# A change to a kernel

A Trainium2 kernel in raw Bass. Each change is traced through the code before it is run; then its result is given, and at the end why.

## The inputs

From the reference program:

~~~python
kernel_name = 'mk_xattn_ffn_d2_seqx_r4_d69b72'
~~~

The reference program's inputs, by name, type and shape:

~~~text
x: float32 [2, 512, 1024]
ctx_4096: float32 [2, 1024, 1024]
mask_SxS2_bk0: bool [512, 1024]
L0_xattn_w_q: float32 [1024, 1024]
L0_xattn_w_k: float32 [256, 1024]
L0_xattn_w_v: float32 [256, 1024]
L0_xattn_w_out: float32 [1024, 1024]
L0_ffn_W_base: float32 [1024, 1024]
L0_ffn_b_base: float32 [1024]
L0_ffn_enc0: float32 [32, 1024]
L0_ffn_enc1: float32 [8, 1024]
L0_ffn_coefs0: float32 [3, 1024, 32]
L0_ffn_coefs1: float32 [3, 1024, 8]
L0_ffn_mask0: bool [3, 1024, 32]
L0_ffn_mask1: bool [3, 1024, 8]
L1_xattn_x1_scale: float32 [1]
L1_xattn_x1_zp: float32 [1]
L1_xattn_x2_scale: float32 [1]
L1_xattn_x2_zp: float32 [1]
L1_ffn_W_res: float32 [16, 1024]
L1_ffn_W_pre: float32 [4, 1024]
L1_ffn_W_post: float32 [4, 1024]
L1_ffn_H_res_base: float32 [4, 4]
L1_ffn_H_pre_base: float32 [4]
L1_ffn_H_post_base: float32 [4]
L1_ffn_gate: float32 [1]
L1_ffn_W_branch: float32 [256, 256]
~~~

## The kernel

This version passes the check below. Parts that the changes do not touch are left out, as marked.

~~~python
from contextlib import ExitStack
import numpy as np
import concourse.bass as bass
import concourse.mybir as mybir
F32 = mybir.dt.float32
F32R = mybir.dt.float32r
BF16 = mybir.dt.bfloat16
U8 = mybir.dt.uint8
ALU = mybir.AluOpType
ACT = mybir.ActivationFunctionType
AX = mybir.AxisListType
ds = bass.ds
P = 128
B, S, D = 2, 512, 1024
S2 = 1024
TOK = B * S
NT = TOK // P
KT = D // P
HEADS, GROUPS, DH = 32, 8, 32
HPG = HEADS // GROUPS
BG = B * GROUPS
KVT = GROUPS * DH // P
QT = S // P
NK = S2 // P
HALF = 512
# ... lines 26 to 32 left out
STREAMS, CH = 4, 256
# ... lines 34 to 45 left out
class Handover:
    def __init__(self, nc, right, stack):
# ... lines 48 to 54 left out
        self.mk8 = self.XS[:, NT - 1, :].bitcast(U8).rearrange("p (t k) -> p t k", t=QT)
# ... lines 56 to 60 left out
    def store_last(self, sp, KHd, KLd):
        rows, cols = slice((B * KVT - 1) * P, B * KVT * P), slice(HALF, S2)
        sp.dma_start(KHd[rows, cols], self.oh[:, 1, :].bitcast(F32)).then_inc(self.stored[1], 16)
        sp.dma_start(KLd[rows, cols], self.ol[:, 1, :].bitcast(F32)).then_inc(self.stored[1], 16)
# ... lines 65 to 74 left out
def stage_a(nc, ident, hand, x, ctx_in, ctxT, mask, w_q, w_k, w_v, quant, QHd, QLd, KHd, KLd, Vd, Q2d):
    with ExitStack() as stack:
# ... lines 77 to 169 left out
        def _(sp):
# ... lines 171 to 194 left out
            def store(m):
                sp.wait_ge(mm_free, m + 1 + 4)
                src, r = weights(m // 2)
                if src is w_q:
                    row = slice(r * P + m % 2 * (GROUPS * P), r * P + m % 2 * (GROUPS * P) + P)
                    hi_dst, lo_dst = (d.rearrange("a r q -> (a r) q")[row, :] for d in (QHd, QLd))
                else:
                    b = int(m >= M_K1)
                    rows = slice(b * GROUPS * DH + r * P, b * GROUPS * DH + (r + 1) * P)
                    cols = slice(m % 2 * HALF, (m % 2 + 1) * HALF)
                    hi_dst, lo_dst = KHd[rows, cols], KLd[rows, cols]
                sp.dma_start(hi_dst, oh[:, m % 2, :].bitcast(F32)).then_inc(stored[m % 2], 16)
                sp.dma_start(lo_dst, ol[:, m % 2, :].bitcast(F32)).then_inc(stored[m % 2], 16)
# ... lines 208 to 225 left out
            for m in range(2):
                store(m)
            load_w(4)
            for m in range(2, 4):
                store(m)
# ... lines 231 to 239 left out
            for t in range(KT):
# ... lines 241 to 244 left out
                store(M_Q + 2 * t)
                store_q2(t)
                store(M_Q + 2 * t + 1)
# ... lines 248 to 256 left out
            for c in range(KT, 2 * KT):
# ... lines 258 to 260 left out
                if m == M_LAST + 1:
                    store(M_LAST)
                store_q2(c)
                if m < M_V1:
                    store(m)
# ... lines 266 to 574 left out
class LastUnit:
# ... lines 576 to 588 left out
    def weigh(self, pe, kts):
        UQ = 2 * P
        pe.wait_ge(self.kept[kts[0] // (NK // 2)], BG * QT * HPG)
# ... lines 592 to 597 left out
    def spread(self, pe, ident):
        pe.wait_ge(self.rec_ready, 2 * BG)
        pe.wait_ge(self.O_kept, BG)
        for qt in range(QT):
# ... lines 602 to 609 left out
    def spread_out(self, pool, u):
        n = QT * HPG
# ... lines 612 to 621 left out
    def store(self, sp, AOd):
        sp.wait_ge(self.AO_ready, BG)
        sp.dma_start(AOd[BG - 1], self.AOs[:, 1, :]).then_inc(self.stored[1], 16)
    def wait_stores(self, engine):
        engine.wait_ge(self.stored[0], 16 * (BG // 2))
        engine.wait_ge(self.stored[1], 16 * (BG // 2) + 16)
def stage_b(nc, ident, hand, QHd, QLd, KHd, KLd, Vd, AOd, early, start_early_loads, end):
    with ExitStack() as stack:
# ... lines 630 to 633 left out
        STEPS = QT * HPG
# ... lines 635 to 645 left out
        mbias = sb("b_mbias", [P, QT, S2], BF16)
        Qs, Ks, Vs, mk8 = hand.Qs, hand.Ks, hand.Vs, hand.mk8
        wide = hand.oh[:, 0, :].bitcast(F32).rearrange("p (t n) -> p t n", t=QT)
# ... lines 649 to 671 left out
        def _(sp):
            def store(bg, u):
                sp.wait_ge(AO_ready, bg + 1)
                sp.dma_start(AOd[ds(bg, 1)].rearrange("a p q -> p (a q)"), AOs[:, u, :]).then_inc(stored[u], 16)
# ... lines 676 to 681 left out
            with sp.Fori(0, BG // 2 - 1) as it:
                for u in range(2):
# ... lines 684 to 687 left out
                    store(it * 2 + u, u)
# ... lines 689 to 692 left out
            store(BG - 2, 0)
        @block.tensor
        def _(pe):
# ... lines 696 to 717 left out
            def spread_rec(it, u):
                pe.wait_ge(rec_ready, it * 4 + 2 * u)
                pe.wait_ge(O_kept, it * 2 + u)
                for qt in range(QT):
# ... lines 722 to 757 left out
        def _(act):
            def exponentials(it, k, first=False):
                if first and k == 1:
                    act.wait_ge(hand.v_stored, 16 * B)
                if first and k == PR - 1:
                    act.wait_ge(gp_ready, QT - 1)
# ... lines 764 to 852 left out
        def _(pool):
# ... lines 854 to 856 left out
            for qt in range(1, QT):
# ... lines 858 to 862 left out
            pool.wait_ge(gp_ready, QT)
# ... lines 864 to 870 left out
class EarlyLoads:
    def __init__(self, nc, stack, XR):
        self.XR = XR
        self.src = stack.enter_context(nc.sbuf_tensor("c_src", [P, 2, D], F32))
        self.wst = stack.enter_context(nc.sbuf_tensor("c_wst", [P, 2, D], F32))
# ... lines 876 to 878 left out
    def start(self, sp, w_out, W_base):
        for h in range(2):
            ks = slice(h * (KT // 2), (h + 1) * (KT // 2))
            sp.dma_start(self.XR[:, ks, :], w_out[h * (D // 2):(h + 1) * (D // 2), :].rearrange(
# ... lines 883 to 885 left out
    def load_attention(self, sp, AOd, t):
        b, qt = divmod(t, QT)
# ... lines 888 to 890 left out
class QuantLoads:
# ... lines 892 to 897 left out
    def start(self, sp, quant, Q2d):
        for i in range(4):
            sp.dma_start(self.par[:, i:i + 1], quant[i].partition_broadcast(P)).then_inc(self.par_in, 16)
        for b in range(B):
            rows = Q2d[b * S2:(b + 1) * S2, :].rearrange("(k p) n -> p k n", p=P)
            sp.dma_start(self.q2[:, b * NK:(b + 1) * NK, :], rows).then_inc(self.q2_in[b], 16)
class TailLoads:
    NL = STREAMS * STREAMS + 2 * STREAMS
    def __init__(self, nc, stack, at):
# ... lines 907 to 910 left out
        self.wb = sb("e_wb", [P, CH // P, CH], 4 * KB)
# ... lines 912 to 926 left out
class Streams:
    def __init__(self, nc, stack):
# ... lines 929 to 934 left out
        self.XN = nc.alloc_sbuf_tensor_at("XN", [P, NT, D], F32, offset=nc.sbuf_base)
def stage_cd(nc, ident, XR, streams, right, early, late, tail_in, x, W_base, b_base, AOd, quant, Q2d, enc0, enc1, coefs0, coefs1, mask0,
            mask1, fourier, end, sems):
    with ExitStack() as stack:
# ... lines 939 to 944 left out
        rstd, nmr, meansq, rowterm, LG, XN = (streams.rstd, streams.nmr, streams.meansq, streams.rowterm, streams.LG,
                                              streams.XN)
# ... lines 947 to 972 left out
        LG_GROUPS = ((0, QT), (QT, NT - 2), (NT - 2, NT))
# ... lines 974 to 1080 left out
        def slot(t):
            return slice(t % QT * P, (t % QT + 1) * P)
# ... lines 1083 to 1087 left out
        def _(sp):
# ... lines 1089 to 1097 left out
            end.store(sp, AOd)
# ... lines 1099 to 1101 left out
            sp.dma_start(XR[:, 0, :], x[0:P, :]).then_inc(x_in[0], 16)
            sp.dma_start(XR[:, 1:NT, :], x[P:TOK, :].rearrange("(t p) n -> p t n", p=P)).then_inc(x_in[1], 16)
# ... lines 1104 to 1119 left out
            for i in range(1, NT):
                if i - 1 in END:
                    load_base(END[i - 1])
                if i + 3 == QT:
# ... lines 1124 to 1135 left out
        def _(pe):
            def turn(dst_slot, rows, done):
                for k in range(KT):
                    last = pe.transpose(psT[:, dst_slot, k, :], rows[:, k * P:(k + 1) * P], ident[:])
# ... lines 1140 to 1224 left out
            def product_q(t):
# ... lines 1226 to 1230 left out
                for n in range(2):
                    cols = slice(n * HALF, (n + 1) * HALF)
                    for k in range(KT):
                        mm = pe.matmul(psM[:, t % 2, cols], q1T[:, t % 2, k, :], q2[:, t // QT * NK + k, cols],
# ... lines 1235 to 1245 left out
            def turn_x(t):
# ... lines 1247 to 1251 left out
                for k in range(KT):
                    last = pe.transpose(psX(t)[:, k, :], XR[:, t, k * P:(k + 1) * P], ident[:])
                last.then_inc(x_turned, 1)
            def logits(g):
# ... lines 1256 to 1264 left out
                first = a % QT * P
# ... lines 1266 to 1293 left out
            for t in range(NT):
# ... lines 1295 to 1299 left out
                if t == QT + 1:
# ... lines 1301 to 1311 left out
        def _(act):
# ... lines 1313 to 1317 left out
            def norm(t, u, turned_count):
# ... lines 1319 to 1321 left out
                act.activation(src[:, u, :].rearrange("p (a n) -> p a n", a=1), XR[:, ds(t, 1), :], ACT.Identity,
# ... lines 1323 to 1336 left out
            for k in range(KT):
                act.wait_ge(wo_in[k // (KT // 2)], 16)
                act.activation(WOh[:, k, :], XR[:, k, :], ACT.Copy).then_inc(wo_hi, 1)
# ... lines 1340 to 1379 left out
            def scale_y(t):
# ... lines 1381 to 1383 left out
                act.activation(y[:, t % 2, :], XR[:, t, :], ACT.Relu, bias=qbias[:, t:t + 1], scale=qscale[:, t:t + 1]
# ... lines 1385 to 1401 left out
            def keep_x(t):
                act.wait_ge(x_turned, t + 1)
                if t == QT:
                    act.wait_ge(logits_mm, 1)
                rows = slice(0, KT // 2 if t == NT - 1 else KT)
                act.copy(xT[:, rows, slot(t)], psX(t)[:, rows, :]).then_inc(x_kept, 1)
# ... lines 1408 to 1425 left out
            for t in range(NT):
                if 1 < t + 1 < NT:
                    keep_q(t + 1)
                if t == QT + 2:
# ... lines 1430 to 1444 left out
        def _(dve):
# ... lines 1446 to 1467 left out
            def residual(t, u, tiles_before):
                row = XR[:, ds(t, 1), :].rearrange("p a n -> p (a n)")
# ... lines 1470 to 1492 left out
            def add_update(t):
                rows = wst[:, t % 2, :].rearrange("p (k n) -> p k n", k=KT)
                dve.wait_ge(lowrank, t + 1)
                dve.wait_ge(w_in[t % 2], 16 * (t // 2 + 1))
                dve.tensor_tensor(rows, psT[:, 0, :, :], rows, ALU.add).then_inc(w_added, 1)
# ... lines 1498 to 1504 left out
            for k in range(KT):
                lo_part(WOl[:, k, :], XR[:, k, :], WOh[:, k, :], wo_hi, k + 2, wo_split)
# ... lines 1507 to 1568 left out
            def combine(t):
                row = XR[:, t, :]
# ... lines 1571 to 1645 left out
        def _(pool):
# ... lines 1647 to 1652 left out
            with pool.Fori(0, NT) as t:
                row = XR[:, ds(t, 1), :].rearrange("p a n -> p (a n)")
                pool.wait_ge(normed, t + 1)
                pool.tensor_tensor(row, row, wst[:, 0, :], ALU.add).then_inc(biased, 1)
            for t in range(NT):
                pool.wait_ge(scaled, t + 1)
                pool.wait_ge(col_ready, t // QT + 1)
# ... lines 1660 to 1663 left out
                pool.tensor_tensor(XR[:, t, :], XR[:, t, :], colterm[:, t // QT, :], ALU.add).then_inc(corrected, 1)
# ... lines 1665 to 1669 left out
def stage_e(nc, ident, XR, streams, tail, out):
    with ExitStack() as stack:
        def sb(name, shape, dt=F32):
            return stack.enter_context(nc.sbuf_tensor(name, shape, dt))
        def sem(name):
            return stack.enter_context(nc.semaphore(name))
        NL = tail.NL
        NR = STREAMS * STREAMS
        ROUNDS = (7, 21, 21)
        NEAR = 4
        assert 1 + sum(ROUNDS) == SINK_ITERS
        CHAINS = 2
        CHT = CH // P
        wb, base, gt, par_in = tail.wb, tail.base, tail.gt, tail.par_in
        LG, XN, rowterm, rstd, nmr = streams.LG, streams.XN, streams.rowterm, streams.rstd, streams.nmr
        sb("e_below", [P, NT, D])
        TG = P // STREAMS
        QB = 7
        NQ = 2 * NT
        gi = sb("e_gi", [P, STREAMS, STREAMS])
        lift = sb("e_lift", [P, 2])
        soft2 = sb("e_soft2", [P, NT, 2, 2])
        mx = sb("e_mx", [P, NT, 2])
        hp = sb("e_hp", [P, NT, 2 * STREAMS])
        sums = sb("e_sums", [P, 2 * NT + 1])
        hinv = sb("e_hinv", [P, 2 * NT + 1])
        hs = sums[:, 0:2 * NT].rearrange("p (t g n) -> p t g n", g=2, n=1)
        gp = hinv[:, 2 * NT:2 * NT + 1]
        Z = sb("e_Z", [P, NT, STREAMS, STREAMS])
        zx = sb("e_zx", [P, NT, STREAMS])
        zc = sb("e_zc", [P, NT, STREAMS])
        E0 = sb("e_E0", [P, NT, STREAMS, STREAMS])
        M = sb("e_M", [P, NT, STREAMS, STREAMS])
        MT = sb("e_MT", [P, NT, STREAMS, STREAMS])
        T = sb("e_T", [P, NT, STREAMS, STREAMS])
        ra = sb("e_ra", [P, NT, STREAMS])
        cb = sb("e_cb", [P, NT, STREAMS])
        H = sb("e_H", [P, NT, NR])
        xpT = sb("e_xpT", [P, 2, CHT, P])
        yp = sb("e_yp", [P, 2, D])
        dp = sb("e_dp", [P, 2, STREAMS, P])
        XNg = sb("e_XNg", [P, NT, STREAMS, CH])
        block_ident = sb("e_block_ident", [P, TG])
        row_g = sb("e_row_g", [P, STREAMS, NT])
        Hd = sb("e_Hd", [P, NT, STREAMS, STREAMS, TG])
        psT = stack.enter_context(nc.psum_tensor("e_psT", [P, 2, KT, P], F32))
        psP2 = stack.enter_context(nc.psum_tensor("e_psP", [P, 2, HALF], F32))
        psY2 = stack.enter_context(nc.psum_tensor("e_psY", [P, 2, HALF], F32))
        psP = [psP2[:, u, 0:CH].rearrange("p (k n) -> p k n", k=CHT) for u in range(2)]
        psY = psY2[:, 0, 0:CH]
        psT_flat = psT[:].rearrange("p u k n -> p (u k n)")
        psZ = [psT_flat[:, q * HALF:(q + 1) * HALF] for q in range(4)] + [psP2[:, u, :] for u in range(2)] + [psY2[:, 0, :]]
        psH = psY2[:, 1, 0:STREAMS * NT * STREAMS].rearrange("p (g t i) -> p g t i", g=STREAMS, t=NT)
        psR = psY2[:, 1, HALF - STREAMS * NT:HALF].rearrange("p (g t) -> p g t", g=STREAMS)
        assert len(psZ) == QB
        setup = sem("e_setup")
        gate_step = sem("e_gate_step")
        lg = sem("e_lg")
        exps = sem("e_exps")
        soft_step = sem("e_soft_step")
        chain = sem("e_chain")
        sink = sem("e_sink")
        pre_spread = sem("e_pre_spread")
        pre_mm = sem("e_pre_mm")
        pre_kept = sem("e_pre_kept")
        branch = sem("e_branch")
        post_scaled = sem("e_post_scaled")
        post_mm = sem("e_post_mm")
        post_added = sem("e_post_added")
        spread = sem("e_spread")
        streams_in = sem("e_streams_in")
        mixed_pe = sem("e_mixed_pe")
        rows_added = sem("e_rows_added")
        rows_kept = sem("e_rows_kept")
        out_done = sem("e_out_done")
        block = stack.enter_context(nc.Block())
        def group(g):
            return slice(g * TG, (g + 1) * TG)
        def stream(n):
            return slice(n * CH, (n + 1) * CH)
# ... lines 1750 to 1755 stand in the diff
            else:
                engine.wait_ge(rows_added, q + 1 - QB)
        def psD(u):
# ... lines 1759 to 1784 stand in the diff
            def pre_stream(t):
                pe.wait_ge(pre_spread, t + 1)
                if t >= 2:
                    pe.wait_ge(pre_kept, t - 1)
                for k in range(CHT):
                    for n in range(STREAMS):
                        last = pe.matmul(psP[t % 2][:, k, :], XN[:, t, n * CH + k * P:n * CH + (k + 1) * P],
                                         dp[:, t % 2, n, :], start=(n == 0), stop=(n == STREAMS - 1))
                last.then_inc(pre_mm, 1)
            def branch_product(t):
                pe.wait_ge(pre_kept, t + 1)
                if t:
                    pe.wait_ge(post_scaled, t)
                for k in range(CHT):
                    last = pe.matmul(psY, xpT[:, t % 2, k, :], wb[:, k, :], start=(k == 0), stop=(k == CHT - 1))
                last.then_inc(branch, 1)
            def post_sum(t):
                if t >= 2:
                    pe.wait_ge(post_added, t - 1)
                def part(g, rows, first):
                    for i in range(STREAMS):
                        last = pe.matmul(psD(t % 2)[group(i), g * CH:(g + 1) * CH], ident[:, group(g)], rows[:, stream(i)],
                                         start=first, stop=not first)
                    return last
                for g in range(0, STREAMS, 2):
                    part(g, XR[:, t, :], True)
                pe.wait_ge(post_scaled, t + 1)
                for g in range(0, STREAMS, 2):
                    part(g, yp[:, t % 2, :], False)
                    part(g + 1, XR[:, t, :], True)
                    last = part(g + 1, yp[:, t % 2, :], False)
                last.then_inc(post_mm, 1)
            for g in range(STREAMS):
                for i in range(STREAMS):
                    last = pe.matmul(psR[group(i), g, :], ident[:, group(g)], rowterm[:], start=True, stop=True)
            last.then_inc(spread, 1)
            pre_stream(0)
            for t in range(NT):
                branch_product(t)
                if t + 1 < NT:
                    pre_stream(t + 1)
                post_sum(t)
            pe.wait_ge(post_added, NT)
# ... lines 1828 to 1834 stand in the diff
                for n in range(STREAMS):
                    last = pe.matmul(psH[group(n), g, :, :], ident[:, group(g)], by_stream[:, n, :, :], start=True, stop=True)
            last.then_inc(spread, 1)
            for q in range(NQ):
                t, u = divmod(q, 2)
                if u == 0:
                    pe.wait_ge(sink, t + 3)
                if q >= QB:
                    wait_half(pe, q - QB)
                for g in (2 * u, 2 * u + 1):
                    last = pe.matmul(psZ[q % QB][:, g % 2 * CH:(g % 2 + 1) * CH],
                                     Hd[:, t, g, :, :].rearrange("p i r -> p (i r)"), XNg[:, t, g, :],
                                     start=(q >= QB), stop=(q >= QB or g % 2 == 1))
                last.then_inc(mixed_pe, 1)
        @block.scalar
        def _(act):
            act.wait_ge(setup, 2)
            act.wait_ge(lg, 2)
            act.activation(E0[:], Z[:], ACT.Exp, bias=lift[:, 1:2]).then_inc(exps, 1)
            act.wait_ge(lg, 4)
            act.activation(MT[:], T[:].rearrange("p t i j -> p t j i"), ACT.Exp, bias=lift[:, 0:1]).then_inc(exps, 1)
            act.activation(M[:], T[:], ACT.Exp, bias=lift[:, 0:1]).then_inc(exps, 1)
            act.wait_ge(soft_step, 1)
            act.activation(hp[:], LG[:, :, NR:NL], ACT.Exp).then_inc(exps, 1)
            def pre_diagonals(t):
                act.activation(XN[:, t, :], XR[:, t, :], ACT.Identity, bias=nmr[:, t:t + 1], scale=rstd[:, t:t + 1])
                if t >= 2:
                    act.wait_ge(pre_mm, t - 1)
                for n in range(STREAMS):
                    last = act.activation(dp[:, t % 2, n, :], ident[:], ACT.Copy, scale=hp[:, t, n:n + 1])
                last.then_inc(pre_spread, 1)
            def keep_pre(t):
                act.wait_ge(pre_mm, t + 1)
                if t >= 2:
                    act.wait_ge(branch, t - 1)
                act.copy(xpT[:, t % 2, :, :], psP[t % 2]).then_inc(pre_kept, 1)
            def post_scale(t):
                act.wait_ge(branch, t + 1)
                if t >= 2:
                    act.wait_ge(post_mm, t - 1)
                for n in range(STREAMS):
                    last = act.activation(yp[:, t % 2, n * CH:(n + 1) * CH], psY, ACT.Copy,
                                          scale=hp[:, t, STREAMS + n:STREAMS + n + 1])
                last.then_inc(post_scaled, 1)
            def keep_sum(t):
                act.wait_ge(post_mm, t + 1)
                for g in range(STREAMS):
                    cols = slice(g * CH, (g + 1) * CH)
                    last = act.activation(XR[:, t, cols], psD(t % 2)[:, cols], ACT.Identity, bias=row_g[:, g, t:t + 1])
                last.then_inc(post_added, 1)
            act.wait_ge(spread, 1)
            act.copy(row_g[:], psR).then_inc(exps, 1)
            act.wait_ge(exps, 5)
            act.wait_ge(soft_step, 4)
            pre_diagonals(0)
            keep_pre(0)
            pre_diagonals(1)
            for t in range(NT):
                post_scale(t)
                if t + 1 < NT:
                    keep_pre(t + 1)
                if t + 2 < NT:
                    pre_diagonals(t + 2)
                keep_sum(t)
# ... lines 1899 to 1904 stand in the diff
            def over(a, n):
                return a.unsqueeze(a.ndim).to_broadcast(list(a.shape) + [n])
            dve.wait_ge(par_in, 80)
            Zl = LG[:, :, 0:NR].rearrange("p t (i j) -> p t i j", i=STREAMS)
            dve.tensor_reduce(zx[:], Zl, AX.X, ALU.max).then_inc(lg, 1)
            dve.wait_ge(lg, 1)
            dve.tensor_tensor(Z[:], Zl, over(zx[:], STREAMS), ALU.subtract).then_inc(lg, 1)
            dve.wait_ge(lg, 2)
            by_col = "p t i j -> p t j i"
            dve.tensor_reduce(zc[:], Z[:].rearrange(by_col), AX.X, ALU.max).then_inc(lg, 1)
            dve.wait_ge(lg, 3)
            dve.tensor_tensor(T[:], Z[:], zc[:].unsqueeze(2).to_broadcast([P, NT, STREAMS, STREAMS]), ALU.subtract
                              ).then_inc(lg, 1)
            dve.wait_ge(exps, 1)
            dve.tensor_reduce(zx[:], E0[:], AX.X, ALU.add).then_inc(lg, 1)
            dve.wait_ge(lg, 5)
            dve.reciprocal(ra[:], zx[:]).then_inc(lg, 1)
            dve.tensor_reduce(mx[:], LG[:, :, NR:NL].rearrange("p t (g n) -> p t g n", g=2), AX.X, ALU.max
                              ).then_inc(lg, 1)
            dve.tensor_reduce(block_ident[:], ident[:].rearrange("p (n r) -> p r n", n=STREAMS), AX.X, ALU.add
                              ).then_inc(lg, 1)
            dve.wait_ge(lg, 6)
            dve.wait_ge(exps, 3)
            cuts = [NT * c // CHAINS for c in range(CHAINS + 1)]
            groups = [(c, slice(cuts[c], cuts[c + 1])) for c in range(CHAINS)]
            def times(n, axis, factor, out, src):
                for c, g in groups:
                    f = factor[:, g, :].unsqueeze(axis).to_broadcast([P, g.stop - g.start, STREAMS, STREAMS])
                    dve.wait_ge(chain, n + c)
                    dve.tensor_tensor(out[:, g], src[:, g], f, ALU.mult).then_inc(chain, 1)
            def inverse_sum(n, out):
                for c, g in groups:
                    dve.wait_ge(chain, n + c)
                    dve.tensor_reduce(zx[:, g, :], T[:, g], AX.X, ALU.add).then_inc(chain, 1)
                for c, g in groups:
                    dve.wait_ge(chain, n + (CHAINS + c))
                    dve.reciprocal(out[:, g, :], zx[:, g, :]).then_inc(chain, 1)
            def row_step(n):
                times(n, 2, cb, T, M)
                inverse_sum(n + CHAINS, ra)
            def col_step(n):
                times(n, 2, ra, T, MT)
                inverse_sum(n + CHAINS, cb)
            STEP = 3 * CHAINS
            col_step(1)
            def iterations(rounds, n, near=None):
                for i in range(rounds):
                    if near is not None and i == rounds - NEAR:
                        dve.sem_inc(near, 1)
                    row_step(n + i * 2 * STEP)
                    col_step(n + i * 2 * STEP + STEP)
                return n + rounds * 2 * STEP
            n = STEP + 1
            n = iterations(ROUNDS[0], n)
            dve.wait_ge(soft_step, 3)
            dve.wait_ge(gate_step, 1)
            dve.reciprocal(hinv[:], sums[:]).then_inc(lg, 1)
            n = iterations(ROUNDS[1], n)
            times(n, 3, ra, M, M)
            for c, g in groups:
                dve.wait_ge(chain, n + CHAINS + c)
                dve.tensor_scalar(cb[:, g, :], cb[:, g, :], float(np.exp(LIFT)), None, ALU.mult).then_inc(chain, 1)
            times(n + 2 * CHAINS, 2, cb, M, M)
            for c, g in groups:
                dve.wait_ge(chain, n + 3 * CHAINS + c)
                dve.tensor_copy(MT[:, g], M[:, g].rearrange(by_col)).then_inc(chain, 1)
            for c, g in groups:
                dve.wait_ge(chain, n + 4 * CHAINS + c)
                dve.memset(cb[:, g, :], float(np.exp(-LIFT / 2))).then_inc(chain, 1)
            n += 5 * CHAINS
            n = iterations(ROUNDS[2], n, sink)
            times(n, 3, ra, T, M)
            times(n + CHAINS, 2, cb, T, T)
            dve.wait_ge(chain, n + (3 * CHAINS - 1))
            dve.wait_ge(gate_step, 3)
            Hv = H[:]
            Tf = T[:].rearrange("p t i j -> p t (i j)")
            dve.scalar_tensor_tensor(out=Hv, in0=Tf, scalar=gp,
                                     in1=gi[:].rearrange("p i j -> p (i j)").unsqueeze(1).to_broadcast([P, NT, NR]),
                                     op0=ALU.mult, op1=ALU.add).then_inc(sink, 1)
            dve.wait_ge(spread, 2)
            dve.wait_ge(lg, 9)
            for t in range(NT):
                dve.tensor_tensor(Hd[:, t], psH[:, :, t, :].unsqueeze(3).to_broadcast([P, STREAMS, STREAMS, TG]),
                                  block_ident[:].unsqueeze(1).unsqueeze(1).to_broadcast([P, STREAMS, STREAMS, TG]),
# ... lines 1990 to 2035 left out
def program(nc, x, ctx_in, ctxT, mask, w_q, w_k, w_v, w_out, W_base, b_base, enc0, enc1, coefs0, coefs1, mask0, mask1,
# ... lines 2037 to 2045 left out
    with nc.sbuf_tensor("ident", [P, P], F32) as ident, ExitStack() as right, ExitStack() as sems:
        hand = Handover(nc, right, sems)
        stage_a(nc, ident, hand, x, ctx_in, ctxT, mask, w_q, w_k, w_v, quant, QHd, QLd, KHd, KLd, Vd, Q2d)
        with nc.sbuf_tensor("XR", [P, NT, D], F32) as XR, ExitStack() as kept:
            streams = Streams(nc, kept)
            with ExitStack() as stack:
                early = EarlyLoads(nc, stack, XR)
# ... lines 2053 to 2056 left out
                tail = stage_cd(nc, ident, XR, streams, right, early, late,
                                (W_res, W_pre, W_post, H_res_base, H_pre_base, H_post_base, gate, W_branch), x, W_base,
                                b_base, AOd, quant, Q2d, enc0, enc1, coefs0, coefs1, mask0, mask1, fourier, end, sems)
            stage_e(nc, ident, XR, streams, tail, out)
# ... lines 2061 to 2088 left out
~~~

## The check

Each version is built for the chip and then run in the instruction-level simulator with its race detector on. The run must end, and the outputs must be finite and agree with the reference within bounds. A version can fail by a data race, a semaphore race, a deadlock, NaN or inf, wrong values, a read of memory that it has not written, or a refusal by the build. The simulator fills memory that was never written with NaN and refuses most reads of bytes that still belong to an earlier tile.

## Change 1, to the kernel above

~~~diff
--- before.py
+++ after.py
@@ -1750,6 +1750,10 @@
         def kept_half(q):
             t, u = divmod(q, 2)
             return XR[:, t, u * HALF:(u + 1) * HALF]
+        def store(engine, t, tiles, i):
+            rows = out[t * P:(t + tiles) * P, stream(i)].rearrange("(g r) c -> r g c", r=TG)
+            engine.dma_start(rows, XR[group(i), t:t + tiles, :].rearrange("r t (g c) -> r (t g) c", c=CH)
+                             ).then_inc(out_done, 16)
         def wait_half(engine, q):
             if q < QB:
                 engine.wait_ge(rows_kept, q + 1)
@@ -1759,26 +1763,22 @@
             return psT[:, u, :, :].rearrange("p k n -> p (k n)")
         @block.sync
         def _(sp):
-            for t in range(0, NT, 2):
-                sp.wait_ge(pre_spread, t + 2)
+            for t in range(0, NT, QT):
+                sp.wait_ge(pre_spread, t + QT)
                 for n in range(STREAMS):
                     for g in range(STREAMS):
-                        sp.dma_start(XNg[group(n), t:t + 2, g, :], XN[group(g), t:t + 2, stream(n)]
+                        sp.dma_start(XNg[group(n), t:t + QT, g, :], XN[group(g), t:t + QT, stream(n)]
                                      ).then_inc(streams_in, 16)
-            def store(t, g0, gn):
-                rows = out[t * P + g0 * TG:t * P + (g0 + gn) * TG, :]
-                for i in range(STREAMS):
-                    sp.dma_start(rows[:, stream(i)].rearrange("(g r) c -> r g c", g=gn),
-                                 XR[group(i), t, g0 * CH:(g0 + gn) * CH].rearrange("r (g c) -> r g c", g=gn)
-                                 ).then_inc(out_done, 16)
-            for t in range(NT - 1):
-                wait_half(sp, 2 * t)
-                wait_half(sp, 2 * t + 1)
-                store(t, 0, STREAMS)
-            for u in range(2):
-                wait_half(sp, 2 * (NT - 1) + u)
-                store(NT - 1, 2 * u, 2)
-            sp.wait_ge(out_done, 16 * STREAMS * (NT + 1))
+            for t in range(0, NT, 2):
+                both = t < QT
+                if not both:
+                    wait_half(sp, 2 * t + 1)
+                    for i in range(2):
+                        store(sp, t, 1, i)
+                wait_half(sp, 2 * t + 3)
+                for i in range(STREAMS if both else 2):
+                    store(sp, t if both else t + 1, 1 + both, i)
+            sp.wait_ge(out_done, 16 * (2 * STREAMS + STREAMS * QT))
         @block.tensor
         def _(pe):
             pe.wait_ge(par_in, 80)
@@ -1828,7 +1828,7 @@
             pe.wait_ge(sink, 1)
             for q in range(QB):
                 pe.matmul(psZ[q], ident[:], kept_half(q), start=True, stop=False)
-            pe.wait_ge(streams_in, 16 * STREAMS * STREAMS * (NT // 2))
+            pe.wait_ge(streams_in, 16 * STREAMS * STREAMS * (NT // QT))
             pe.wait_ge(sink, 2)
             by_stream = H[:].rearrange("p t (i n) -> p n t i", n=STREAMS)
             for g in range(STREAMS):
@@ -1899,6 +1899,10 @@
             for q in range(QB):
                 act.wait_ge(mixed_pe, q + 1)
                 act.copy(kept_half(q), psZ[q]).then_inc(rows_kept, 1)
+            for t in range(QT, NT):
+                wait_half(act, 2 * t + 1)
+                for i in range(2, STREAMS):
+                    store(act, t, 1, i)
         @block.vector
         def _(dve):
             dve.sem_inc(chain, CHAINS)
~~~

### Trace

1. The diff, hunk by hunk, with NT=8, QT=4, STREAMS=4, CH=256, HALF=512, TG=32, QB=7, NQ=16.
 - Hunk 1 adds `store(engine, t, tiles, i)`: DRAM `out`, SBUF `XR`, semaphore `out_done`.
 - Hunk 2 changes `sp`: the `XNg` loads go from 2-tile to 4-tile pieces (`XN`, `pre_spread`, `streams_in`). The output loop now walks `t` in steps of 2 with fewer `wait_half` calls, and the final `out_done` count changes.
 - Hunk 3 changes the `streams_in` threshold on `pe`.
 - Hunk 4 makes `act` issue output DMAs for tiles 4..7, streams 2 and 3, behind `wait_half(act, 2 * t + 1)`.

2. Hunk 1, shapes. For t=0, tiles=2, i=1, `out[0:256, 256:512]` with "(g r) c -> r g c", r=32, becomes [32, 8, 256], and row 32g+r holds g = 4*tile + block. The source `XR[32:64, 0:2, :]` with "r t (g c) -> r (t g) c" has t step 1024 and g step 256, so (t g) merges into one step of 256 with count 8, giving [32, 8, 256]. The old store sent `XR[group(i), t, g*CH + c]` to row t*128 + g*32 + r, column stream(i). The new indices name the same pairs. Partitions come from dim 0 only, and DRAM and SBUF are both reachable by DMA. The addressing closes.

3. Hunk 2, loads. Trips are t=0 and t=4. At t=0, `sp.wait_ge(pre_spread, t + QT)` waits for 4. `pre_spread` rises once per `pre_diagonals(t)`, on the last `dp` activation, after the activation that writes `XN[:, t, :]`. The Trainium skill's PSUM page says the ScalarE queue is strict FIFO and that engine-attached updates fire on completion, so value 4 covers tiles 0..3. At t=4 the value is 8, reached by `pre_diagonals(7)`, which is called at t=5 of the act loop. That call does not depend on `XNg`, so no cycle appears. Both sides are [32, 4, 256].

4. Hunk 3, count. The loads number 2 × 16 = 32 DMAs, each adding 16, which makes 512. The wait is 16*4*4*(8//4) = 512. The full total is required, so no partial completion can satisfy it. Closed.

5. `out_done` count. SP at t=0 and t=2 issues 4 stores each, 8 in all. At t=4 and t=6 it issues 2 + 2 each, 8 more. Act issues 4 tiles × 2 streams = 8. The total is 24, or 384. The wait is 16*(2*4 + 4*4) = 384. Increments come from two queues, but only the complete total is waited for. The destinations differ: SP writes streams 0 and 1 of tiles 4..7, act writes streams 2 and 3. Closed.

6. Hunk 4, order on `act`. The stores follow all seven copies `act.copy(kept_half(q), psZ[q]).then_inc(rows_kept, 1)`. For t=4, `wait_half(act, 9)` takes the else branch: `rows_added >= 9+1-7 = 3`. For t=7 it is `rows_added >= 9`, the last of the nine halves 7..15. Halves 8 and 9 are counted by 2 and 3, so one wait on the odd half covers both if the increments come in order of q, as `q + 1 - QB` counts them. `pe` needs `rows_kept` only up to 7 and then `rows_added`, neither of which is delayed by act's later DMA issue. No deadlock shows.

7. SP output waits by hand. Each tile t consists of halves 2t and 2t+1. Trip t=0 has `both` true: `wait_half(sp, 3)` takes `q < QB`, giving `rows_kept >= 4`. Act writes halves in order 0,1,2,3, so tiles 0 and 1 are complete. Trip t=4: `wait_half(sp, 9)` is `rows_added >= 3` for halves 8 and 9, then `wait_half(sp, 11)` is `rows_added >= 5`. Trip t=6: 13 gives 7 and 15 gives 9. These trips stay wholly on one counter.

8. Trip t=2 also has `both` true, since 2 < 4. `store(sp, 2, 2, i)` reads `XR[group(i), 2:4, :]`, halves 4, 5, 6 and 7. The only new wait is `wait_half(sp, 7)`, which is `rows_added >= 1`. Halves 4, 5 and 6 are written by `act` and counted in `rows_kept` as 5, 6 and 7. The highest `rows_kept` value SP has waited for is 4, from trip 0. The removed loop called `wait_half(sp, 4)`, `(5)` and `(6)`, asking for `rows_kept` 5, 6 and 7 before reading those halves; these waits went with the block.

9. Does `rows_added >= 1` carry those copies by another route? Half 7 needs the PE product q=7. There `wait_half(pe, q - QB)` is `wait_half(pe, 0)`, which is `rows_kept >= 1`, for reuse of bank `psZ[0]`. It also waits `sink >= 6` when u is 0 at q=6; `sink` is raised by the vector engine's `Hd` work, which depends on `spread` and `lg`. PE products 4, 5 and 6 are earlier on the same queue, but a finished product only permits act to copy; it does not say that act has copied. So the printed chain to half 7 carries `rows_kept >= 1` and nothing higher. The lines that raise `rows_added` are left out; nothing printed has them wait on `rows_kept` 7.

10. Could engine timing close it? Act performs seven PSUM copies of 512 columns, and the vector engine builds eight `Hd` tiles and then probably adds, so act may usually finish first. That is a duration, not an order: engines have independent streams and synchronise only through semaphores, as the Trainium skill's architecture page states. SP's DMA reads of `XR[:, 2, 0:1024]` and `XR[:, 3, 0:512]` are therefore unordered with act's writes of halves 4..6.

11. Weighing. Shapes, counts and the act-side stores hold. The fault lies where one pair of tiles straddles the boundary between `rows_kept` and `rows_added`: half 7 is on one counter, halves 4..6 on the other. Stale values need an unlucky schedule, while the missing order exists on every schedule and a race detector would see it first. The forecast is a data race on `XR` between act's copies and SP's store at t=2; the remaining doubt is a wait in the left-out lines.

Verdict before the run: it fails with a data race (chance of passing: 7 in 100).

### Result

The version failed with a data race.

~~~text
RaceCondition: Single-core race (core 0)
READ(XR) without proper synchronization with prior op WRITE(XR) which is Activation instruction #823, but this READ is only synchronized with Activation instructions through #822. The current op is SDMA packets on HWDGE queue of SP (qSPDynamicHW) engines 0,1,2,3,4,5,6,7,8,9,10,11,12,13,14,15 (#377 on engine 0).
Prior Instruction I-8138 : ACT TensorCopy wait:S[e_mixed_pe]>=5 out=[dt.float32@XR_set+2048:[[8192, 128], [1, 512]]] in=[dt.float32@e_psP_set:[[1024, 128], [1, 512]]]  update:S[e_rows_kept]++1
Current Instruction I-7470 :  SP DMACopy wait:S[e_rows_added]>=1 out=[dt.float32@out_0_set+262144:[[1024, 32], [32768, 8], [1, 256]]] in=[dt.float32@XR_set+2048:[[8192, 32], [256, 8], [1, 256]]] queue=qSPDynamicHW mode=Copy oob_is_err=True cce_op=AluOpType.bypass single_packet=False ant_dge_precooked=True  update:S[e_out_done]+=16
~~~

## Trying a fix

Step 8 found this. `XR_set+2048` is half 4, copied by #823 behind `e_mixed_pe>=5`; the DMA waits `e_rows_added>=1`, and #822 reflects trip 0's `rows_kept >= 4`. Trip 2 must also wait for `rows_kept >= 7`, which `wait_half(sp, 2 * t + 2)` supplies.

~~~diff
--- before.py
+++ after.py
@@ -1776,4 +1776,5 @@
                     for i in range(2):
                         store(sp, t, 1, i)
+                wait_half(sp, 2 * t + 2)
                 wait_half(sp, 2 * t + 3)
                 for i in range(STREAMS if both else 2):
~~~

At t=2 the new wait is `rows_kept >= 7`, covering halves 4 to 6, and `rows_added >= 1` covers half 7. The other trips gain only a lower count of a counter they already wait on. Both totals are reachable without any store, so no cycle arises, and `out_done` stays at 384. Some doubt remains over a second fault that the race hid, likely in act's new stores or in left-out lines. Chance of passing: 92 in 100.

The patched version passed the check.

The run confirms that SP's wait at `t = 2` for `rows_kept >= 7` closes the race, and no second fault appeared; the patched version was not run on a chip. The patch cures the fault. At the other trips it asks for a lower count of a counter that is waited on next, so it adds no order there and keeps the two-tile stores and act's one-tile stores. The hunks were not tested one by one.

## Why change 1 failed

A wait on one semaphore orders the work that its count covers and whatever was already ordered before that work, and nothing else; engines synchronise only through semaphores, as the architecture page of the Trainium skill states. Here `rows_added >= 1` reaches back to the copies only as far as `rows_kept >= 1`. Before the change, SP waited for each half by its own number, so halves 4 to 6 were awaited on `rows_kept` before the switch to `rows_added`.

On a chip the DMA could store stale `XR`; such a loss is possible, not certain, and was not run.

The trace in hindsight. The forecast was right. Step 8 decided it, and step 9, which tested the indirect route and found only `rows_kept >= 1`, holds as well.

Step 6's order of increments, step 9's remark on what raises `rows_added`, and step 10's "probably adds" rested on left-out lines or a guess. The result settles the doubt left in step 11: no hidden wait orders half 4's copy before the store. The patched version keeps the same counts for `out_done` and `streams_in`, and its pass bears out steps 4 and 5.

To carry over. When per-piece waits are merged into one wait on the last piece, check whether every piece is counted by the same semaphore. Where a helper such as `wait_half` switches counters at an index, each batch that straddles the switch needs a wait on both, unless the work behind the one wait was itself ordered after the other counter's last needed increment.
